# A change to a kernel

A Trainium2 kernel in raw Bass. Each change is traced through the code before it is run; then its result is given, and at the end why.

## The inputs

The reference program's inputs, by name, type and shape:

~~~text
x: float32 [2, 2048, 512]
cond_1024: float32 [2, 512]
L0_cond_Wx: float32 [512, 512]
L0_cond_Wh: float32 [512, 512]
L0_cond_b: float32 [512]
L0_ffn_w1: float32 [2048, 512]
L0_ffn_b1: float32 [2048]
L0_ffn_w2: float32 [512, 2048]
L0_ffn_b2: float32 [512]
~~~

## The kernel

This version passes the check below. Parts that the changes do not touch are left out, as marked.

~~~python
from contextlib import ExitStack
import concourse.bass as bass
from concourse import mybir
ALU = mybir.AluOpType
ACT = mybir.ActivationFunctionType
F32 = mybir.dt.float32
BF16 = mybir.dt.bfloat16
F16 = mybir.dt.float16
U16 = mybir.dt.uint16
I16 = mybir.dt.int16
I32 = mybir.dt.int32
AX_X = mybir.AxisListType.X
# ... lines 13 to 17 left out
FT = F // P
# ... lines 19 to 29 left out
GTOK = 512
# ... lines 31 to 44 left out
KEPT, SPILL = 4, 3
# ... lines 46 to 48 left out
SPILLED = (5, 6, 7)
# ... lines 50 to 56 left out
assert GROUPS == KEPT + SPILL + 1
QUARTERS = 4
PAIRS = FT // 2
# ... lines 60 to 74 left out
    before = [e for e in range(i) if FIRST_BANK[e] == FIRST_BANK[i]]
# ... lines 76 to 80 left out
SCALED_PAIRS = (GROUPS - 1) * PAIRS + LATE // 2
# ... lines 82 to 88 left out
OWN = (0, 4, 8, 12)
# ... lines 90 to 96 left out
def rnn_ffn_program(nc, xT, h0T, wx, wh, bT, w1, b1T, w2, b2T, ident, yT):
    with ExitStack() as ctx:
        def sb(name, shape, dt):
            return ctx.enter_context(nc.sbuf_tensor(name, shape, dt))
        def sem(name):
            return ctx.enter_context(nc.semaphore(name))
        arena_words = (STEPS * KT * COLS + (1 + STEPS) * D + FT * GTOK
                       + HQ_RING * GTOK // 2 + GTOK)
        arena = sb("arena", [P, arena_words], F32)
        def part(at, words, dtype=F32):
            area = arena[:, at:at + words]
            return area if dtype == F32 else area.bitcast(dtype)
        xw_words = STEPS * KT * COLS
        xw_area = part(0, xw_words)
        xw = xw_area.rearrange("p (s k c) -> p s k c", s=STEPS, k=KT)
        q_words = GROUPS * KT * GTOK // 2
        q_ints = part(0, q_words, U16).rearrange("p (g k t) -> p g k t", g=GROUPS, k=KT)
        q = part(0, q_words, F16).rearrange("p (g k t) -> p g k t", g=GROUPS, k=KT)
        states_flat = part(xw_words, (1 + STEPS) * D)
# ... lines 116 to 118 left out
        fixed_words = FIXED * KT * COLS
        fixed_flat = part(work, fixed_words)
        fixed = fixed_flat.rearrange("p (s k c) -> p s k c", k=KT, c=COLS)
        wx_sb = part(work, 2048).rearrange("p (k n) -> p k n", k=KT)
        w_in = part(work + 2048, 4096).rearrange("p (a n) -> p a n", a=2)
        assert fixed_words == 2048 + 4096
        after_fixed = work + fixed_words
        wh_sb = part(after_fixed, 2048).rearrange("p (k n) -> p k n", k=KT)
        wh_high = part(after_fixed + 2048, 1024, F16).rearrange("p (k n) -> p k n", k=KT)
        guess = part(after_fixed + 3072, 512, F16).rearrange("p (a k c) -> p a k c", a=2, k=KT)
        error = guess
        idle_in = part(after_fixed + 3584, GTOK // 2, BF16)
        seam_diff = part(after_fixed + 3584, 512).rearrange("p (k c) -> p k c", k=KT)
        error_first = part(after_fixed + 3584, GTOK // 2, F16).rearrange("p (k c) -> p k c", k=KT)
        def error_of(t):
            return error_first if t == 0 else error[:, t % 2]
        keep_words = FT * GTOK
        keep_at = xw_words + D - keep_words
        assert keep_at + KEPT * keep_words == work + keep_words
        keep_flat = part(keep_at, KEPT * keep_words)
        keep = keep_flat.rearrange("p (g f t) -> p g f t", g=KEPT, f=FT)
        rings = work + keep_words
        hidden = part(rings, HQ_RING * GTOK // 2, U16).rearrange("p (r t) -> p r t", r=HQ_RING)
        hq = part(rings, HQ_RING * GTOK // 2, F16).rearrange("p (r t) -> p r t", r=HQ_RING)
        q_second_ints = part(rings, KT * GTOK // 2, U16).rearrange("p (k t) -> p k t", k=KT)
        q_second = part(rings, KT * GTOK // 2, F16).rearrange("p (k t) -> p k t", k=KT)
        first_at = xw_words + D
        assert first_at == keep_at + STORED_AT[TURNS[0]] * keep_words
        q_first_ints = part(first_at, KT * GTOK // 2, U16).rearrange("p (k t) -> p k t", k=KT)
        q_first = part(first_at, KT * GTOK // 2, F16).rearrange("p (k t) -> p k t", k=KT)
        u_own = part(rings + HQ_RING * GTOK // 2, GTOK, I16).rearrange(
            "p (r t) -> p r t", r=2)
        last_tiles = FT - len(HELD)
        last_keep = part(0, last_tiles * GTOK).rearrange("p (f t) -> p f t", f=last_tiles)
        xb_pair = [part(at, KT * GTOK).rearrange("p (k t) -> p k t", k=KT)
                   for at in (last_tiles * GTOK, 0)]
        def xb(n):
            return xb_pair[n % 2]
        quarter_words = keep_words // QUARTERS
        assert KT * GTOK == quarter_words and last_tiles * GTOK == 3 * quarter_words
        places = ([quarter_words, 2 * quarter_words]
                  + [keep_at + 3 * keep_words + n * quarter_words for n in range(QUARTERS)]
# ... lines 161 to 166 stand in the diff
            at = places[SPILLED.index(g) * QUARTERS + f // QUARTERS] + f % QUARTERS * GTOK
            return part(at, 2 * GTOK).rearrange("p (e t) -> p e t", e=2)
        def whole_ints(g, pair):
            return part(keep_at + whole_slot(g) * keep_words + pair * GTOK, GTOK, U16).rearrange(
                "p (e t) -> p e t", e=2)
        def whole_part(g, c, t):
            half = part(keep_at + whole_slot(g) * keep_words + c * HALF_F * GTOK // 2, HALF_F * GTOK // 2, F16)
            return half.rearrange("p (f t u) -> p f t u", f=HALF_F, t=2)[:, :, t, :]
        def whole_sum(g, m):
            at = keep_at + whole_slot(g) * keep_words + keep_words // 2 + (m - 1) * HALF_F * HALF // 2
            return part(at, HALF_F * HALF // 2, F16).rearrange("p (f u) -> p f u", f=HALF_F)
        y_scaled = part((last_tiles + KT) * GTOK, GTOK)
        assert (last_tiles + KT + 1) * GTOK <= keep_at
        assert Q_SLOT[LAST] * KT * GTOK // 2 >= last_tiles * GTOK
        w1_words = sb("w1_words", [P, KT * F // 2], F32)
        w1t = w1_words[:, :].bitcast(F16).rearrange("p (k f) -> p k f", k=KT)
        wx_sums = w1_words[:, 0:4 * 2 * HALF].rearrange("p (i k n) -> p i k n", i=4, k=2)
        w2t = sb("w2t", [P, FT, D], F16)
        w1_ints = w2t
        x_done = x_in[:, X_ORDER[2]:X_ORDER[2] + 2]
        assert X_ORDER[3] == X_ORDER[2] + 1
        w2_ints = x_done.bitcast(F16).rearrange("p g k t -> p (g k t)").rearrange(
            "p (i f) -> p i f", i=KT)
        w2_words = HALF_F * HALF // 2
        assert 4 * w2_words == KT * F // 2
        def w2_part(c, r):
            return w2t[:, c * HALF_F:(c + 1) * HALF_F, r * HALF:(r + 1) * HALF]
        def w2_sum(m):
            area = w1_words[:, m * w2_words:(m + 1) * w2_words].bitcast(F16)
            return area.rearrange("p (f n) -> p f n", f=HALF_F)
        def last_at(f):
            return f if f < HELD[0] else f - len(HELD)
        def last_pair(f):
            return last_keep[:, last_at(f):last_at(f) + 2, :]
        spill = nc.dram_tensor("spill", (SPILL, P, keep_words), F32, kind="Internal").ap()
        id32 = sb("id32", [P, P], F32)
        ones = sb("ones", [1, P], F32)
        b_sb = sb("b_sb", [P, KT], F32)
        b1_sb = sb("b1_sb", [P, FT], F32)
        b2_sb = sb("b2_sb", [P, KT], F32)
        w1_absmax = sb("w1_absmax", [P, FT], F32)
        w1_scale = sb("w1_scale", [P, FT], F32)
# ... lines 209 to 267 left out
        added_01 = sem("added_01")
        added_11 = sem("added_11")
        bits_set = sem("bits_set")
        guess_laid = sem("guess_laid")
        guess_z = sem("guess_z")
        guess_ready = sem("guess_ready")
        z_ready = sem("z_ready")
        sum_ready = sem("sum_ready")
        state_ready = sem("state_ready")
        fix_bits_set = sem("fix_bits_set")
        fixed_laid = sem("fixed_laid")
        fixed_z = sem("fixed_z")
        fixed_ready = sem("fixed_ready")
        error_ready = sem("error_ready")
        error_link = sem("error_link")
        fixed_copied = sem("fixed_copied")
        seams_moved = sem("seams_moved")
        stat_link = sem("stat_link")
        stat_ready = sem("stat_ready")
        stat_turned = sem("stat_turned")
        row_ready = sem("row_ready")
        stat_spread = sem("stat_spread")
        seams_judged = sem("seams_judged")
        seams_counted = sem("seams_counted")
        row_known = sem("row_known")
        row_spread = sem("row_spread")
        again_link = sem("again_link")
        q_again = sem("q_again")
        second_again = sem("second_again")
        scales_again = sem("scales_again")
        made_again = sem("made_again")
        kept_again = sem("kept_again")
        flag_ready = sem("flag_ready")
        flag_seen = sem("flag_seen")
        repair_begun = sem("repair_begun")
        sc_link = sem("sc_link")
        first_kept = sem("first_kept")
        q_ready = sem("q_ready")
        acc_ready = sem("acc_ready")
        half_ready = sem("half_ready")
        acc_seen = sem("acc_seen")
        acc_kept = sem("acc_kept")
# ... lines 310 to 316 stand in the diff
        hid_spread = sem("hid_spread")
        sums_scale_ready = sem("sums_scale_ready")
        scales1_ready = sem("scales1_ready")
        scales2_ready = sem("scales2_ready")
        relu_ready = sem("relu_ready")
        own_rounded = sem("own_rounded")
        own_ready = sem("own_ready")
        whole_made = sem("whole_made")
        whole_sums = sem("whole_sums")
        w2_sums = sem("w2_sums")
        quarter_made = sem("quarter_made")
        quarter_taken = sem("quarter_taken")
        hq_used = sem("hq_used")
        y_acc = sem("y_acc")
        y_half = sem("y_half")
        y_ready = sem("y_ready")
        xb_landed = [[sem(f"xb_landed{n}_{k}") for k in range(KT)] for n in range(2)]
        xb_begun = sem("xb_begun")
        xb_ready = sem("xb_ready")
        y_stored = [sem(f"y_stored{k}") for k in range(KT)]
        xT_v = xT.rearrange("(k p) (g t) -> g p k t", p=P, t=GTOK)
        yT_v = yT.rearrange("(k p) (g t) -> g k p t", p=P, t=GTOK)
        xTk_v = xT.rearrange("(k p) (g t) -> g k p t", p=P, t=GTOK)
        w1_v = w1.rearrange("(i a p) d -> i p a d", a=4, p=P)
        w2_v = w2.rearrange("(i p) f -> i p f", p=P)
        def load_flag(engine):
            return engine.value_load(redo_flag[:, :], min_val=0, max_val=P)
        def while_flagged(engine, flag, repair, then):
            with engine.If(flag != 0):
                with engine.Fori(1, CHUNKS) as r:
                    again = load_flag(engine)
                    with engine.If(again != 0):
                        repair(r)
                then()
        def wx_part(c, r):
            return wx_sb[:, 2 * c:2 * c + 2, r * HALF:(r + 1) * HALF]
        def x_part(i, c, t):
            return x_in[:, X_ORDER[i], 2 * c:2 * c + 2, t * HALF:(t + 1) * HALF]
        def x_sum(i, n):
            if n == 3:
                return x_part(i, 0, 1)
            if i < GROUPS - 2:
# ... lines 359 to 361 left out
            at = (1, 2, 4).index(n) * 2 * HALF
# ... lines 363 to 368 left out
        def _(sp):
# ... lines 370 to 374 left out
            def load_x(i, par, first=False):
                if not first:
                    sp.wait_ge(x_landed[par], (i - 2) * 8 if par == 0 else (i - 1) * 8)
                nc.sync.dma_start(x_in[:, X_ORDER[i]], xT_v[X_ORDER[i]]).then_inc(x_landed[par], 16)
            def load_w(g, par, piece):
                sp.wait_ge(w_in_free, g + 1)
                nc.sync.dma_start(*piece).then_inc(w_landed[par], 16)
            def w1_piece(i, par):
                return w_in[:, par, :].rearrange("p (a d) -> p a d", a=4), w1_v[i]
            load_x(1, 1, first=True)
            load_w(0, 0, w1_piece(0, 0))
            load_x(2, 0, first=True)
            nc.sync.dma_start(wh_sb[:, :, :], wh.rearrange("(k p) n -> p k n", p=P)).then_inc(wh_in, 16)
            load_w(1, 1, w1_piece(1, 1))
            load_x(3, 1)
            load_x(4, 0)
            load_w(2, 0, w1_piece(2, 0))
            load_x(5, 1)
            load_w(3, 1, w1_piece(3, 1))
            load_x(6, 0)
            load_w(4, 0, (w_in[:, 0, :], w2_v[0]))
            load_x(7, 1)
            for i in range(5, GROUPS):
                load_w(i, i % 2, (w_in[:, i % 2, :], w2_v[i - 4]))
            sp.wait_ge(product[3], GROUPS - 1)
            sp.wait_ge(w_in_free, 2 + KT)
            for n in range(FT):
                nc.sync.dma_start_transpose(w1t[:, :, n * P:(n + 1) * P],
                                            w1_ints[:, n, :]).then_inc(w1_turned, 16)
            sp.wait_ge(w1_turned, 16 * FT)
            sp.wait_ge(w_in_free, 2 + 2 * KT)
            for i in range(KT):
                nc.sync.dma_start_transpose(w2t[:, :, i * P:(i + 1) * P],
                                            w2_ints[:, i, :]).then_inc(w2_turned, 16)
            piece = keep_words // QUARTERS
            per = PAIRS // QUARTERS
            for s, g in enumerate(SPILLED):
                for n in range(QUARTERS):
                    sp.wait_ge(acc_kept, ACC_RING + TURNS.index(g) * PAIRS + (n + 1) * per)
                    if s > 0:
                        sp.wait_ge(spilled[n], 16 * s)
                    at = STORED_AT[g] * keep_words + n * piece
# ... lines 417 to 439 stand in the diff
                    nc.sync.dma_start(yT_v[tokens(ORDER[n]), d], xb(n)[:, d]).then_inc(y_stored[d], 16)
            def load_again(n):
                for d in range(KT):
                    if n > 1:
                        sp.wait_ge(y_stored[d], (n - 1) * 16)
                    nc.sync.dma_start(xb(n)[:, d], xTk_v[tokens(ORDER[n]), d]).then_inc(xb_landed[n % 2][d], 16)
            sp.wait_ge(acc_ready, GROUPS * PAIRS)
            load_again(0)
# ... lines 448 to 454 stand in the diff
                        fetch(k)
                store(n)
                if n + 2 < GROUPS:
                    load_again(n + 2)
                for k in fetches.get(n, ()) if n > 0 else ():
                    fetch(k)
            for d in range(KT):
                sp.wait_ge(y_stored[d], 16 * GROUPS)
        @block.gpsimd
        def _(pool):
            nc.gpsimd.dma_start(states[:, 0, :, 0:BATCH], h0T).then_inc(h0_in, 16)
            nc.gpsimd.dma_start(b1_sb[:, :], b1T).then_inc(b12_in, 16)
            nc.gpsimd.dma_start(b2_sb[:, :], b2T).then_inc(b12_in, 16)
            nc.gpsimd.memset(ones[:, :], 1.0).then_inc(ones_set, 1)
            nc.gpsimd.memset(ones_col[:, :], 1.0).then_inc(ones_set, 1)
            def x_sums(i):
                pool.wait_ge(x_landed[i % 2], i * 8 + 8 * (i % 2))
                if i == GROUPS - 2:
                    pool.wait_ge(xw_acc, KT)
                elif i > 2:
                    pool.wait_ge(product[4], i - 2)
                if i == GROUPS - 1:
                    pool.wait_ge(product[3], 1)
                done = 4 * (i - 1)
                nc.gpsimd.tensor_tensor(x_sum(i, 1), x_part(i, 0, 1), x_part(i, 0, 0),
                                        ALU.subtract).then_inc(x_sums_ready, 1)
                pool.wait_ge(x_sums_ready, done + 1)
                nc.gpsimd.tensor_tensor(x_sum(i, 3), x_part(i, 1, 1), x_part(i, 0, 1),
                                        ALU.subtract).then_inc(x_sums_ready, 1)
                nc.gpsimd.tensor_tensor(x_sum(i, 2), x_part(i, 1, 1), x_sum(i, 1),
                                        ALU.subtract).then_inc(x_sums_ready, 1)
                pool.wait_ge(x_sums_ready, done + 3)
                nc.gpsimd.tensor_tensor(x_sum(i, 4), x_part(i, 1, 0), x_sum(i, 2),
                                        ALU.subtract).then_inc(x_sums_ready, 1)
            for i in range(1, GROUPS):
                x_sums(i)
            pool.wait_ge(scales2_ready, 1)
            for n in range(GROUPS):
                for d in range(KT):
                    pool.wait_ge(xb_landed[n % 2][d], n // 2 * 16 + 16)
                    nc.gpsimd.tensor_scalar(xb(n)[:, d], xb(n)[:, d], bq2[:, d:d + 1], None,
                                            ALU.add).then_inc(xb_ready, 1)
        @block.tensor
        def _(pe):
# ... lines 499 to 507 left out
            def half_product(n, at, weights, x_half, first=False):
                for k in range(2):
# ... lines 510 to 519 left out
                    elif k == 0 and guess_of(n) is not None:
# ... lines 521 to 722 left out
            def first_products(turn, states_in, last=False):
                for pair in range(PAIRS):
                    pe.wait_ge(acc_kept, turn * PAIRS + pair + 1)
# ... lines 726 to 734 left out
            def repair(r):
                pe.wait_ge(acc_kept, ACC_RING + PAIRS)
# ... lines 737 to 743 left out
            def first_again():
# ... lines 745 to 752 left out
                pe.wait_ge(kept_again, PAIRS)
# ... lines 754 to 757 left out
            for pair in range(SECOND_UNCHECKED, PAIRS):
# ... lines 759 to 762 left out
                else:
                    pe.wait_ge(acc_kept, PAIRS + pair + 1)
# ... lines 765 to 773 left out
            all_kept = ACC_RING + GROUPS * PAIRS - len(HELD) // 2
# ... lines 775 to 790 left out
            def wait_hidden(g, f):
                first = f - f % 2
                mine = sum(o < first for o in OWN)
                if first in OWN:
                    pe.wait_ge(own_ready, g * len(OWN) + mine + 1)
                else:
                    pe.wait_ge(relu_ready, g * (PAIRS - len(OWN)) + first // 2 - mine + 1)
# ... lines 798 to 826 left out
            def quarter_product(at, weights, hidden_quarter, first=False):
# ... lines 828 to 833 left out
                mm.then_inc(quarter_made, 1)
            def products_by_quarters(i):
                g = ORDER[BY_QUARTERS[i]]
                chain_bank, plain_bank, other_bank = QUARTER_BANKS[i]
                pe.wait_ge(whole_made, (i + 1) * PAIRS)
# ... lines 839 to 857 left out
            for n in range(GROUPS):
                if n in BY_QUARTERS:
                    products_by_quarters(BY_QUARTERS.index(n))
                else:
                    second_products(PLAIN.index(n))
        @block.scalar
        def _(act):
# ... lines 865 to 1022 left out
            for t in range(1, FIXED + 1):
# ... lines 1024 to 1030 left out
                elif t == 8:
                    keep_first(0, slice(HALF, GTOK)).then_inc(first_kept, 1)
                elif t == 9:
                    keep_first(1, slice(0, HALF))
                elif t == 10:
                    keep_first(1, slice(HALF, GTOK)).then_inc(acc_kept, 1)
                elif t == 11:
# ... lines 1038 to 1040 left out
            first_pairs_kept(2, PAIRS)
# ... lines 1042 to 1049 left out
            def kept_once_more():
                act.wait_ge(scales_again, 1)
                for pair in range(PAIRS):
                    act.wait_ge(made_again, pair + 1)
                    keep_first(2 * pair)
                    keep_first(2 * pair + 1).then_inc(kept_again, 1)
                act.wait_ge(made_again, PAIRS + SECOND_UNCHECKED)
            while_flagged(act, load_flag(act), repair, kept_once_more)
            def keep_pair(out, f, first_kept=None):
                for e in range(2):
                    kept = keep_tile(out[:, e, :], f + e, (f + e) % 8)
                    if e == 0 and first_kept is not None:
                        kept.then_inc(first_kept, 1)
                kept.then_inc(acc_kept, 1)
            for turn, g in enumerate(TURNS[:-1]):
                if turn == 0:
                    continue
                at = STORED_AT[g]
                staged = [s for s, h in enumerate(SPILLED)
                          if STORED_AT[h] == at and TURNS.index(h) < turn]
                if at == 2:
                    act.wait_ge(q_ready, KT + GROUPS - 1)
                if turn == 2:
                    act.wait_ge(q_ready, KT + SPILL)
                for pair in range(PAIRS):
                    act.wait_ge(acc_ready, turn * PAIRS + pair + 1)
                    if turn >= 2:
                        act.wait_ge(kept_seen, (turn - 2) * PAIRS + pair + 1)
                    if staged and pair % (PAIRS // QUARTERS) == 0:
                        act.wait_ge(spilled[pair * QUARTERS // PAIRS], (staged[-1] + 1) * 16)
                    f = 2 * pair
                    keep_pair(keep[:, at, f:f + 2, :], f)
            for pair in range(PAIRS):
                f = 2 * pair
                if f not in HELD:
                    act.wait_ge(acc_ready, (GROUPS - 1) * PAIRS + pair + 1)
                    if f > HELD[-1]:
                        act.wait_ge(acc_seen, pair - HELD[0] // 2 + 1)
                    keep_pair(last_keep[:, last_at(f):last_at(f) + 2, :], f,
                              first_kept=spare_kept if f % 8 == SPARE_BANK and f > HELD[-1] else None)
            act.wait_ge(scales1_ready, 1)
            def hidden_source(g, f):
                if g == LAST:
                    return last_pair(f)
                return fetched_pair(g, f) if g in SPILLED else keep[:, g, f:f + 2, :]
# ... lines 1095 to 1101 stand in the diff
                        made = nc.scalar.activation(
                            hidden[:, (f + e) % HQ_RING, :], bank[:, (f + e) % 8, :], ACT.Relu,
                            bias=bias1[:, f + e:f + e + 1], scale=scale1[:, f + e:f + e + 1])
                else:
                    made = nc.scalar.activation(hidden[:, f % HQ_RING:f % HQ_RING + 2, :],
                                                hidden_source(g, f), ACT.Relu,
                                                scale=s_hid_inv[:, 0:1])
                made.then_inc(relu_ready, 1)
            def whole_pairs(i, first, end):
                g = ORDER[BY_QUARTERS[i]]
                for pair in range(first, end):
# ... lines 1113 to 1119 stand in the diff
            def scale_output(i):
                d = KT - 1
                act.wait_ge(hq_used, HQ_RING + i * FT + FT)
                act.wait_ge(y_ready, Y_RING + PLAIN[i] * KT)
                nc.scalar.mul(y_scaled[:, :], bank[:, 4 + d, :],
                              s2_bits[:, d:d + 1]).then_inc(y_half, 1)
            ring_pair(0, 2)
            ring_pair(0, 6)
            whole_pairs(0, 0, 2)
            act.wait_ge(scales2_ready, 1)
            ring_pair(0, 10)
            whole_pairs(0, 2, 4)
            ring_pair(0, 14)
            whole_pairs(0, 4, 6)
            ring_pair(1, 2)
            scale_output(0)
            ring_pair(1, 6)
# ... lines 1137 to 1153 stand in the diff
                ins.then_inc(link, 1)
                dve.wait_ge(link, value)
            nc.vector.memset(idle_in, 0.0).then_inc(idle_set, 1)
            nc.vector.memset(seam_over[:, 3:4], 0.0)
            dve.sem_inc(w_in_free, 2)
            W_LINKS = 6
            def begin_integers(g, scales, inverses, absmax, first, n, halfway=None):
                par = g % 2
                dve.wait_ge(w_landed[par], g * 8 + (16 - 8 * par))
                src = w_in[:, par, :].rearrange("p (a d) -> p a d", a=n)
                cols = slice(first, first + n)
                linked(nc.vector.tensor_reduce(absmax[:, cols], src, AX_X, ALU.max,
                                               apply_absolute_value=True), w_link, g * W_LINKS + 1)
                linked(nc.vector.tensor_scalar(scales[:, cols], absmax[:, cols], EPS, 1.0 / W_MAX,
                                               ALU.max, ALU.mult), w_link, g * W_LINKS + 2)
                linked(nc.vector.reciprocal(inverses[:, cols], scales[:, cols]), w_link,
                       g * W_LINKS + 3)
                for a in range(n):
                    if halfway is not None and a == n // 2:
                        halfway()
                    last = nc.vector.tensor_scalar(src[:, a, :], src[:, a, :],
                                                   inverses[:, first + a:first + a + 1], ROUND,
                                                   ALU.mult, ALU.add)
                linked(last, w_link, g * W_LINKS + 4)
            def end_integers(g, ints):
                flat = w_in[:, g % 2, :]
                linked(nc.vector.tensor_scalar(flat, flat, ROUND + W_MIN, ROUND + W_MAX,
                                               ALU.max, ALU.min), w_link, g * W_LINKS + 5)
                linked(nc.vector.tensor_scalar(ints, flat, ROUND, None, ALU.subtract), w_link,
                       g * W_LINKS + 6)
                dve.sem_inc(w_in_free, 1)
            def begin(g, halfway=None):
                if g < KT:
                    begin_integers(g, w1_scale, w1_inv, w1_absmax, 4 * g, 4, halfway)
                else:
                    begin_integers(g, w2_scale, w2_inv, w2_absmax, g - KT, 1)
            def end(g):
                if g < KT:
                    end_integers(g, w1_ints[:, 4 * g:4 * g + 4, :].rearrange("p a d -> p (a d)"))
                else:
                    end_integers(g, w2_ints[:, g - KT, :])
            for k in range(KT):
# ... lines 1196 to 1391 left out
            def beside_step(t):
# ... lines 1393 to 1395 left out
                elif t == 2:
# ... lines 1397 to 1399 left out
                elif t == 3:
                    quantise_first(1, q_ready)
                    quantise_first(2, q_ready)
                elif t == 4:
                    quantise_first(3, q_ready)
                    scale_of_sums(chain)
                elif t == 5:
                    bits_of_sums(chain)
                    bias_steps(chain, b1_sb, s1_inv, t1)
                elif t == 6:
# ... lines 1410 to 1458 left out
            def scaled_again():
# ... lines 1460 to 1464 left out
                dve.wait_ge(acc_ready, PAIRS + SECOND_UNCHECKED)
                dve.wait_ge(acc_kept, ACC_RING + PAIRS)
# ... lines 1467 to 1477 left out
                dve.wait_ge(kept_again, PAIRS)
# ... lines 1479 to 1482 left out
            for turn, g in enumerate(TURNS):
                if turn + AHEAD < GROUPS:
                    quantise_ahead(turn + AHEAD)
                for pair in range(LATE // 2 if g == LAST else PAIRS):
                    f = first_tile(2 * pair) if turn == 0 else 2 * pair
                    dve.wait_ge(acc_kept, ACC_RING + turn * PAIRS + pair + 1)
                    source = last_pair(f) if g == LAST else keep[:, STORED_AT[g], f:f + 2, :]
                    nc.vector.tensor_reduce(hid_parts[:, columns:columns + 1], source, AX_XY,
                                            ALU.max).then_inc(kept_seen, 1)
                    columns += 1
            for f, width in ((LATE, 2), (LATE + 2, 2), (LATE + 4, 2), (LATE + 6, 1), (LATE + 7, 1)):
                if f == FT - 2:
                    dve.wait_ge(half_ready, 1)
                else:
                    dve.wait_ge(acc_ready, (GROUPS - 1) * PAIRS + f // 2 + 1)
                last = nc.vector.tensor_reduce(late_max[:, f - LATE:f - LATE + width],
                                               bank[:, f % 8:f % 8 + width, :], AX_X, ALU.max)
                if f != FT - 2:
                    last.then_inc(acc_seen, 1)
            dve.wait_ge(kept_seen, SCALED_PAIRS)
            dve.wait_ge(acc_seen, PAIRS - HELD[0] // 2)
            chain(nc.vector.tensor_tensor(late_max[:, :], late_max[:, :], s1_bits[:, LATE:FT],
                                          ALU.mult))
            chain(nc.vector.tensor_tensor(hid_parts[:, SCALED_PAIRS:], late_max[:, :],
                                          bq1[:, LATE:FT], ALU.add))
            nc.vector.tensor_reduce(s_hid[:, :], hid_parts[:, :], AX_X, ALU.max).then_inc(hid_ready, 1)
            dve.wait_ge(hid_turned, 1)
            nc.vector.tensor_reduce(stat_row[:, 0:1], bank[0:1, HIDDEN_BANK, 0:P], AX_X,
                                    ALU.max).then_inc(hid_row, 1)
            dve.wait_ge(hid_spread, 1)
            chain(nc.vector.tensor_scalar(s_hid[:, :], bank[:, HIDDEN_BANK, P:P + 1], EPS,
                                          1.0 / ACT_MAX, ALU.max, ALU.mult))
            linked(nc.vector.reciprocal(s_hid_inv[:, :], s_hid[:, :]), scales1_ready, 1)
            def output(i, tiles):
                n = PLAIN[i]
                for d in tiles:
                    dve.wait_ge(xb_ready, n * KT + d + 1)
                    if d == KT - 1:
                        dve.wait_ge(y_half, 1 + i + 1)
                        nc.vector.tensor_tensor(xb(n)[:, d], y_scaled[:, :], xb(n)[:, d],
                                                ALU.add).then_inc(y_ready, 1)
                        continue
                    dve.wait_ge(y_acc, i * (KT - 1) + d + 1)
                    nc.vector.scalar_tensor_tensor(
                        out=xb(n)[:, d], in0=bank[:, 4 + d, :], scalar=s2_bits[:, d:d + 1],
                        in1=xb(n)[:, d], op0=ALU.mult, op1=ALU.add).then_inc(y_ready, 1)
# ... lines 1529 to 1535 stand in the diff
                                                scale1[:, f + e:f + e + 1], bias1[:, f + e:f + e + 1],
                                                ALU.mult, ALU.add).then_inc(own_rounded, 1)
                    dve.wait_ge(own_rounded, 2)
                    dve.wait_ge(hq_used, i * FT + f + 2)
                    nc.vector.tensor_scalar(hidden[:, f % HQ_RING:f % HQ_RING + 2, :], u_own[:, :, :],
                                            0.0, ACT_MAX, ALU.max, ALU.min).then_inc(own_ready, 1)
                    return
                dve.wait_ge(hq_used, i * FT + f + 2)
                if g == LAST:
                    source = last_pair(f)
                else:
                    source = fetched_pair(g, f) if g in SPILLED else keep[:, g, f:f + 2, :]
                nc.vector.tensor_scalar(hidden[:, f % HQ_RING:f % HQ_RING + 2, :], source,
                                        s_hid_inv[:, :], 0.0, ALU.mult,
                                        ALU.max).then_inc(own_ready, 1)
            def w2_sum_made(m, a, b, op):
                if m in (1, 3):
                    dve.wait_ge(w2_sums, m)
                nc.vector.tensor_tensor(w2_sum(m), a, b, op).then_inc(w2_sums, 1)
            def difference(g, m, a, b):
                nc.vector.tensor_tensor(whole_sum(g, m), a, b, ALU.subtract).then_inc(whole_sums, 1)
            def first_sums(i):
                g = ORDER[BY_QUARTERS[i]]
                dve.wait_ge(whole_made, (i + 1) * PAIRS)
                difference(g, 1, whole_part(g, 0, 1), whole_part(g, 0, 0))
                difference(g, 3, whole_part(g, 1, 1), whole_part(g, 0, 1))
            def second_sums(i):
                g = ORDER[BY_QUARTERS[i]]
                dve.wait_ge(whole_sums, 4 * i + 1)
                difference(g, 2, whole_part(g, 1, 1), whole_sum(g, 1))
                dve.wait_ge(whole_sums, 4 * i + 3)
                difference(g, 4, whole_part(g, 1, 0), whole_sum(g, 2))
            def take(i, made, r, t, at, done):
                n = BY_QUARTERS[i]
                dve.wait_ge(quarter_made, 7 * i + made)
                if made > 1:
                    dve.wait_ge(quarter_taken, TAKEN * i + min(made - 1, TAKEN))
                for j in range(2):
                    d = 2 * r + j
                    dve.wait_ge(xb_ready, n * KT + d + 1)
                    block = xb(n)[:, d, t * HALF:(t + 1) * HALF]
                    added = nc.vector.scalar_tensor_tensor(
# ... lines 1578 to 1583 left out
            ring_pair(0, OWN[0])
            ring_pair(0, OWN[1])
            chain(nc.vector.tensor_scalar(s2[:, :], w2_scale[:, :], s_hid[:, :], None, ALU.mult))
            chain(nc.vector.reciprocal(s2_inv[:, :], s2[:, :]))
            chain(nc.vector.tensor_scalar(s2_bits[:, :], s2[:, :], 1.0 / BITS_UNIT, None, ALU.mult))
            bias_steps(chain, b2_sb, s2_inv, t2)
            quantised_bias(chain, bq2, b2_sb, s2, t2)
            chain(nc.vector.tensor_scalar(scale1[:, :], s1_bits[:, :], s_hid_inv[:, :], None, ALU.mult))
            chain(nc.vector.tensor_scalar(bias1[:, :], bq1[:, :], s_hid_inv[:, :], None, ALU.mult))
            dve.sem_inc(scales2_ready, 1)
            ring_pair(0, OWN[2])
            w2_sum_made(0, w2_part(0, 1), w2_part(1, 1), ALU.add)
            ring_pair(0, OWN[3])
            w2_sum_made(1, w2_sum(0), w2_part(0, 0), ALU.subtract)
            ring_pair(1, OWN[0])
            output(0, range(KT - 1))
            ring_pair(1, OWN[1])
            output(0, range(KT - 1, KT))
            ring_pair(1, OWN[2])
            w2_sum_made(2, w2_part(0, 0), w2_part(0, 1), ALU.subtract)
            w2_sum_made(3, w2_part(1, 0), w2_sum(1), ALU.subtract)
            ring_pair(1, OWN[3])
            first_sums(0)
            second_sums(0)
            def takes(i, after):
                chain_bank, plain_bank, other_bank = QUARTER_BANKS[i]
                take(i, 1, 0, 0, chain_bank, quarter_taken)
                take(i, 2, 0, 0, plain_bank, quarter_taken)
                after(2)
                take(i, 3, 0, 1, chain_bank, quarter_taken)
                after(3)
                take(i, 4, 1, 1, other_bank, quarter_taken)
                after(4)
                take(i, 5, 1, 1, chain_bank, quarter_taken)
                after(5)
                take(i, 6, 0, 1, other_bank, y_ready)
                after(6)
                take(i, 7, 1, 0, chain_bank, y_ready)
                after(7)
            def part_of_last_sums(part_of):
                i = 3
                g = ORDER[BY_QUARTERS[i]]
                m, a, b, other_sum = ((1, (0, 1), (0, 0), None), (3, (1, 1), (0, 1), None),
                                      (2, (1, 1), None, 1), (4, (1, 0), None, 2))[part_of // 2]
                tiles = slice(part_of % 2 * HALF_F // 2, (part_of % 2 + 1) * HALF_F // 2)
                if part_of % 2 == 0:
                    dve.wait_ge(whole_made, i * PAIRS + (PAIRS // 2 if m == 1 else PAIRS))
                    if other_sum is not None:
                        dve.wait_ge(whole_sums, 4 * i + (1 if other_sum == 1 else 3))
                less = whole_part(g, *b) if other_sum is None else whole_sum(g, other_sum)
                made = nc.vector.tensor_tensor(whole_sum(g, m)[:, tiles], whole_part(g, *a)[:, tiles],
                                               less[:, tiles], ALU.subtract)
                if part_of % 2 == 1:
                    made.then_inc(whole_sums, 1)
            for i in range(2):
                output(i + 1, range(KT))
                def next_pairs(after):
                    if after == 2:
                        ring_pair(i + 2, OWN[0])
                    elif after == 4:
                        ring_pair(i + 2, OWN[1])
                takes(i, next_pairs)
                ring_pair(i + 2, OWN[2])
                first_sums(i + 1)
                ring_pair(i + 2, OWN[3])
                second_sums(i + 1)
            output(3, range(KT))
            takes(2, lambda after: part_of_last_sums(after - 2))
            def rest_of_sums(after):
                if after in (2, 3):
                    part_of_last_sums(after + 4)
            takes(3, rest_of_sums)
def kernel(**inputs):
    import numpy as np
    import concourse.bacc as bacc
    from concourse.bass_utils import run_bass_kernel_spmd
    def steps_first(a):
        a = np.asarray(a).reshape(BATCH, CHUNKS, STEPS, D)
        return np.ascontiguousarray(a.transpose(3, 2, 1, 0).reshape(D, NTOK))
    def by_partition(a, tiles):
        return np.ascontiguousarray(np.asarray(a).reshape(tiles, P).T)
    h0 = np.asarray(inputs["cond_1024"]).T.reshape(KT, P, BATCH).transpose(1, 0, 2)
    arrays = {
        "x_t": steps_first(inputs["x"]),
        "h0_t": np.ascontiguousarray(h0),
        "wx": np.ascontiguousarray(inputs["L0_cond_Wx"]),
        "wh": np.ascontiguousarray(inputs["L0_cond_Wh"]),
        "b_t": by_partition(inputs["L0_cond_b"], KT),
        "w1": np.ascontiguousarray(inputs["L0_ffn_w1"]),
        "b1_t": by_partition(inputs["L0_ffn_b1"], FT),
        "w2": np.ascontiguousarray(inputs["L0_ffn_w2"]),
        "b2_t": by_partition(inputs["L0_ffn_b2"], KT),
# ... lines 1676 to 1685 left out
~~~

## The check

Each version is built for the chip and then run in the instruction-level simulator with its race detector on. The run must end, and the outputs must be finite and agree with the reference within bounds. A version can fail by a data race, a semaphore race, a deadlock, NaN or inf, wrong values, a read of memory that it has not written, or a refusal by the build. The simulator fills memory that was never written with NaN and refuses most reads of bytes that still belong to an earlier tile.

## Change 1, to the kernel above

~~~diff
--- before.py
+++ after.py
@@ -161,6 +161,12 @@
                   + [quarter_words, 2 * quarter_words]
                   + [keep_at + FROM_SPILL_AT * keep_words + n * quarter_words
                      for n in range(QUARTERS)])
+        def fetched_of(g, f):
+            return fetched[SPILLED.index(g) * QUARTERS + f // QUARTERS]
+        def fetch_from(k):
+            piece = keep_words // QUARTERS
+            n = k % QUARTERS
+            return spill[k // QUARTERS, :, n * piece:(n + 1) * piece]
         def whole_slot(g):
             return FROM_SPILL_AT if g in SPILLED else g
         def fetched_pair(g, f):
@@ -310,7 +316,7 @@
         spare_kept = sem("spare_kept")
         kept_seen = sem("kept_seen")
         spilled = [sem(f"spilled{n}") for n in range(QUARTERS)]
-        fetched = [sem(f"fetched{n}") for n in range(QUARTERS)]
+        fetched = [sem(f"fetched{k}") for k in range(SPILL * QUARTERS)]
         hid_ready = sem("hid_ready")
         hid_turned = sem("hid_turned")
         hid_row = sem("hid_row")
@@ -417,23 +423,14 @@
                     nc.sync.dma_start(spill[s, :, n * piece:(n + 1) * piece],
                                       keep_flat[:, at:at + piece]).then_inc(spilled[n], 16)
             def fetch(k):
-                s, n = k // QUARTERS, k % QUARTERS
                 if k < 2:
                     sp.wait_ge(relu_ready, PAIRS - len(OWN))
                     sp.wait_ge(own_ready, len(OWN))
-                elif k < 2 + QUARTERS:
+                else:
                     sp.wait_ge(relu_ready, 2 * (PAIRS - len(OWN)))
                     sp.wait_ge(own_ready, 2 * len(OWN))
-                elif k < 2 * QUARTERS:
-                    sp.wait_ge(relu_ready, 3 * (PAIRS - len(OWN)))
-                    sp.wait_ge(own_ready, 3 * len(OWN))
-                else:
-                    sp.wait_ge(quarter_made, 7)
-                sp.wait_ge(spilled[n], 16 * SPILL)
-                if s > 0:
-                    sp.wait_ge(fetched[n], 16 * s)
-                nc.sync.dma_start(part(places[k], quarter_words),
-                                  spill[s, :, n * piece:(n + 1) * piece]).then_inc(fetched[n], 16)
+                sp.wait_ge(spilled[k % QUARTERS], 16 * SPILL)
+                nc.sync.dma_start(part(places[k], quarter_words), fetch_from(k)).then_inc(fetched[k], 16)
             def store(n):
                 for d in range(KT):
                     sp.wait_ge(y_ready, Y_RING + n * KT + d + 1)
@@ -448,7 +445,7 @@
             sp.wait_ge(relu_ready, 1)
             sp.wait_ge(own_ready, 1)
             load_again(1)
-            fetches = {0: (0, 1), 1: (2, 3, 4), 2: (5, 8, 9), 3: (6, 7, 10), 4: (11,)}
+            fetches = {0: (0, 1), 1: (2, 3, 4), 2: (5,)}
             for n in range(GROUPS):
                 if n == 0:
                     for k in fetches[0]:
@@ -1095,7 +1092,7 @@
             def ring_pair(i, f):
                 g = ORDER[PLAIN[i]]
                 if g in SPILLED:
-                    act.wait_ge(fetched[f // QUARTERS], (SPILLED.index(g) + 1) * 16)
+                    act.wait_ge(fetched_of(g, f), 16)
                 act.wait_ge(hq_used, i * FT + f + 2)
                 if g == LAST and f in HELD:
                     for e in range(2):
@@ -1113,7 +1110,7 @@
                     if pair > 0:
                         act.wait_ge(whole_made, i * PAIRS + pair)
                     if g in SPILLED:
-                        act.wait_ge(fetched[2 * pair // QUARTERS], (SPILLED.index(g) + 1) * 16)
+                        act.wait_ge(fetched_of(g, 2 * pair), 16)
                     nc.scalar.activation(whole_ints(g, pair),
                                          keep[:, whole_slot(g), 2 * pair:2 * pair + 2, :],
                                          ACT.Relu, scale=s_hid_inv[:, 0:1]).then_inc(whole_made, 1)
@@ -1137,17 +1134,35 @@
             whole_pairs(0, 6, 8)
             ring_pair(1, 10)
             ring_pair(1, 14)
-            for i in range(2):
-                ring_pair(i + 2, 2)
-                scale_output(i + 1)
-                ring_pair(i + 2, 6)
-                whole_pairs(i + 1, 0, PAIRS)
-                if i == 1:
-                    whole_pairs(3, 0, PAIRS // 2)
-                ring_pair(i + 2, 10)
-                ring_pair(i + 2, 14)
+            def fetch(k):
+                if k < 2 * QUARTERS:
+                    act.wait_ge(relu_ready, 2 * (PAIRS - len(OWN)) + 2)
+                    act.wait_ge(own_ready, 2 * len(OWN) + 2)
+                else:
+                    act.wait_ge(quarter_made, 7)
+                act.wait_ge(spilled[k % QUARTERS], 16 * SPILL)
+                nc.scalar.dma_start(part(places[k], quarter_words), fetch_from(k)).then_inc(fetched[k], 16)
+            ring_pair(2, 2)
+            scale_output(1)
+            ring_pair(2, 6)
+            whole_pairs(1, 0, PAIRS)
+            fetch(6)
+            fetch(7)
+            ring_pair(2, 10)
+            ring_pair(2, 14)
+            fetch(8)
+            fetch(9)
+            ring_pair(3, 2)
+            scale_output(2)
+            ring_pair(3, 6)
+            whole_pairs(2, 0, PAIRS)
+            fetch(10)
+            fetch(11)
+            ring_pair(3, 10)
+            ring_pair(3, 14)
+            whole_pairs(3, 0, PAIRS // 2)
+            scale_output(3)
             whole_pairs(3, PAIRS // 2, PAIRS)
-            scale_output(3)
         @block.vector
         def _(dve):
             def linked(ins, link, value):
@@ -1529,7 +1544,7 @@
             def ring_pair(i, f):
                 g = ORDER[PLAIN[i]]
                 if g in SPILLED:
-                    dve.wait_ge(fetched[f // QUARTERS], (SPILLED.index(g) + 1) * 16)
+                    dve.wait_ge(fetched_of(g, f), 16)
                 if g == LAST and f in HELD:
                     for e in range(2):
                         nc.vector.tensor_scalar(u_own[:, e, :], bank[:, (f + e) % 8, :],
~~~

### Trace

1. Hunks in order.
 - `fetched_of` and `fetch_from`: helpers that pick a semaphore and a piece of the `spill` DRAM tensor by quarter index k.
 - `fetched`: 12 semaphores, one per quarter, in place of 4.
 - Sync `fetch(k)`: k 0..5 only; the `fetched[n]` chain and the waits for k >= 6 go.
 - `fetches`: 6 to 11 leave the sync queue.
 - Scalar `ring_pair` and `whole_pairs`: wait `fetched_of(...)` >= 16.
 - Scalar tail: loop unrolled, fetches 6..11 issued from ScalarE, `whole_pairs(3, 0, PAIRS // 2)` moved behind `ring_pair(3, 14)`, and `scale_output(3)` moved ahead of `whole_pairs(3, PAIRS // 2, PAIRS)`.
 - Vector `ring_pair`: the same new wait.

2. Numbers. OWN has 4 members, and `w1_v` with a=4 over KT=4 gives FT = 16, so PAIRS = 8. GROUPS = 4+3+1 = 8. GTOK = 512, so keep_words = 8192 and a quarter is 2048 words (4 tiles). `4 * w2_words == KT * F // 2` with HALF = 256 gives HALF_F = 8.

3. Semaphore indexing. For g = SPILLED[s], `fetched_of(g, f)` is `fetched[4*s + f//4]`. Tile 0 of group 6 waits on `fetched[4]`; tile 14 of group 7 waits on `fetched[11]`. `fetch_from(k)` takes slot k//4, piece k%4, as the removed slice did. Each semaphore gets one DMA, so 16 can be met only by that DMA landing in full. That also makes the removed `fetched[n] >= 16*s` wait unnecessary for counting. Closed.

4. Do fetches 6 and 7 overwrite live data? Places 6 and 7 are `quarter_words` and `2 * quarter_words`, the same bytes as places 0 and 1, which hold tiles 0..7 of group 5. If group 5 is plain group 2 (ORDER is left out), its readers there are pairs f = 0 and 4 on VectorE and f = 2 and 6 on ScalarE. The new wait is `relu_ready` >= 2*4+2 = 10 and `own_ready` >= 10, which covers exactly two pairs on each engine past the first two groups. Those readers themselves waited for fetches 0 and 1, so the two writes are ordered too. The reduction from 12 to 10 is exact.

5. Fetches 8..11 go to slot FROM_SPILL_AT after `quarter_made` >= 7, the removed condition. `spilled[k % QUARTERS]` >= 48 still orders the DRAM reads behind all the spill stores. The Trainium skill's DMA page allows plain DMAs from the ACT queue through HWDGE, so the new issuer is legal.

6. Could ScalarE block itself at `fetch(8)`? The seven products of i=0 need `whole_made` 8 and VectorE's sums and takes. VectorE reaches `takes(0, ...)` after `output(1, ...)`, which needs `y_half` 3 from `scale_output(1)`, issued earlier on ScalarE. Inside the takes come `ring_pair(2, OWN[0])` and `OWN[1]`, fed by sync fetches. Nothing printed needs a later ScalarE instruction. `whole_pairs(2, ...)` stands ahead of fetches 10 and 11, which would hang only if group 7 were the third quartered group; ORDER is left out, while the half-and-half treatment of i=3 fits group 7 being the fourth. Not a printed fault.

7. Next, the moved pieces of i=3. `whole_ints(g, pair)` writes 512 words at pair*512, and the source of a pair is 1024 words at pair*1024. The chain `act.wait_ge(whole_made, i * PAIRS + pair)` protects ScalarE against itself. Pair 4 reads tiles 8 and 9, words 4096..5119 of the slot.

8. Who else writes those words? `whole_sum(g, m)` starts at `keep_words // 2 + (m - 1) * HALF_F * HALF // 2`; for m=1 that is 4096 + 0, length 8*256/2 = 1024, so words 4096..5119. That is precisely pair 4's source. `part_of_last_sums(0)` writes tiles 0..3 of it (4096..4607, tile 8) and `part_of_last_sums(1)` the remainder (tile 9).

9. What orders that write after pair 4's read? The wait in part 0 is `i * PAIRS + (PAIRS // 2 if m == 1 else PAIRS)` = 24 + 4 = 28. Value 28 means pairs 0..3 of i=3 are done, which covers the operands, both in words 0..2047. Pair 4 is the increment to 29, so this wait does not include it.

10. Is there another order? VectorE runs `output(3, range(KT))` first. For d = 3 it waits `y_half` >= 1+3+1 = 5, the increment from `scale_output(3)`. Before the change `scale_output(3)` followed `whole_pairs(3, PAIRS // 2, PAIRS)` on ScalarE, whose queue the skill gives as strict FIFO; moreover each pair p>0 waited for its predecessor's `whole_made`, so pair 4 had completed before pair 5 was issued, hence before `y_half` 5. After the change `scale_output(3)` comes first, so `y_half` 5 says nothing about pair 4.

11. Remaining candidates on VectorE before part 0: `take(2, 1)` and `take(2, 2)` wait on `quarter_made` 15 and 16, `quarter_taken`, and `xb_ready`. The products of i=2 begin on `whole_made` 24; only those of i=3 ask for 32, and they come later on TensorE. `xb_ready` for n of the third quartered group comes from GpSimd after a sync load, behind earlier stores; neither printed path waits on pair 4. Lines 839 to 857 of TensorE are left out, but the diff does not touch them and no printed wait there concerns 29.

12. Does timing help? After `scale_output(3)` ScalarE starts pair 4 when `whole_made` reaches 28 and its fetched quarter has landed. VectorE meanwhile does the last output addition and four half-block additions before writing. The read may often finish earlier, but no semaphore says so; if group 7's fetch 10 is late, the write may even land first. Parts 2 and up wait for `whole_made` 32, so only m=1 is exposed.

13. Other moved neighbours: `scale_output(3)` itself still waits `hq_used` and `y_ready`, and `y_scaled` lies at (12+4)*512, clear of the slots. `first_sums(2)` needs `whole_made` 24, all issued before the moved half. These close.

14. Ranking. No certain hang or wrong count appears on the printed lines. The unordered pair is VectorE writing `whole_sum(g, 1)` for i=3 over tiles 8 and 9 while ScalarE's pair 4 reads them. It depends on the swap of `scale_output(3)` with the last half of `whole_pairs`, and exists on every schedule as a missing order. The forecast is a data race reported by the detector.

Verdict before the run: it fails with a data race (chance of passing: 8 in 100).

### Result

The version failed with a data race.

~~~text
RaceCondition: Single-core race (core 0)
WRITE(arena) without proper synchronization with prior op READ(arena) which is Activation instruction #471, but this WRITE is only synchronized with Activation instructions through #470.
Prior Instruction I-4474 : ACT Activation wait:S[fetched10]>=16 out=[dt.uint16@arena_set+21504:[[88064, 128], [1, 1024]]] in=[dt.float32@arena_set+12800:[[44032, 128], [1, 1024]], 0, dt.float32@s_hid_inv_set:[[1, 128], [1, 1]], 0] func=ActivationFunctionType.Relu  update:S[whole_made]++1
Current Instruction I-5926 : DVE TensorTensor wait:S[whole_made]>=28 out=[dt.float16@arena_set+25600:[[88064, 128], [1, 1024]]] in=[dt.float16@arena_set+17664:[[88064, 128], [512, 4], [1, 256]], dt.float16@arena_set+17408:[[88064, 128], [512, 4], [1, 256]]] op=AluOpType.subtract 
~~~

## Trying a fix

Steps 8 to 10 found it: the reader I-4474 is pair 4, base 12800; the writer I-5926 is `part_of_last_sums(0)`, fp16 base 25600, the same word, waiting for 28. Activation #471 needs count 29. Raising that wait keeps the moved `scale_output(3)`.

~~~diff
--- before.py
+++ after.py
@@ -1643,5 +1643,5 @@
                 tiles = slice(part_of % 2 * HALF_F // 2, (part_of % 2 + 1) * HALF_F // 2)
                 if part_of % 2 == 0:
-                    dve.wait_ge(whole_made, i * PAIRS + (PAIRS // 2 if m == 1 else PAIRS))
+                    dve.wait_ge(whole_made, i * PAIRS + (PAIRS // 2 + 1 if m == 1 else PAIRS))
                     if other_sum is not None:
                         dve.wait_ge(whole_sums, 4 * i + (1 if other_sum == 1 else 3))
~~~

Count 29 is pair 4's completion, so both halves of sum 1 follow its read; pair 5 starts beyond them, and sum 3 already waits for 32. The new wait should not deadlock: ScalarE reaches pair 4 after `scale_output(3)`, which `output(3, ...)` already needed, and `fetch(10)` was issued earlier. The remaining risk is a later race that this report hid, among the moved fetches or in lines left out. Chance of passing: 88 in 100.

The patched version passed the check.

The run confirms that count 29 is enough order for the check and that the added wait causes no deadlock; the patched version was not run on a chip. The patch cures the fault. It gives up the overlap of `part_of_last_sums(0)` with pair 4, and change 1's moves and fetches all stay. Putting `scale_output(3)` back behind the last half of `whole_pairs` would restore the old order, at the price of that part of change 1; it was not run with the rest of the change.

## Why change 1 failed

The deciding rule comes from the code: a write must be ordered after the readers of the bytes it overwrites as well as after the producers of its operands, here by its own wait or by an earlier one on its engine. Before change 1, `y_half` 5 came after pair 4 and protected its source. The Trainium skill's architecture overview calls unsynchronised access to the same memory a real hazard, so a chip could get wrong values; how often was not run.

The trace in hindsight. The forecast before the first run was right, by the real cause. Steps 8 to 10 decided it, and they hold.

Steps 4 and 6 rested on `ORDER`, which is left out. The result settles step 6's doubt: the semaphore in the message belongs to group 7, and the count in the write's wait to i=3, so group 7 is the fourth quartered group. Step 11 could not see TensorE's left-out lines; the message shows that they supply no order. Step 12's late fetch was not run.

The trace named no second fault, and the patched version passed with one wait raised by one.

To carry over. When an instruction that raises a semaphore is moved ahead of other work on its queue, list the waits on that semaphore and check which reads they covered only through the old order. For a buffer partly rewritten in place, check the waits ahead of a write against readers of the destination as well as producers of the operands.
